# A change to a kernel

A Trainium2 kernel in raw Bass. Each change is traced through the code before it is run; then its result is given, and at the end why.

## The reference

~~~python
import numpy as np
import jax
import jax.numpy as jnp
def _softmax(x, axis=-1):
    return jax.nn.softmax(x, axis=axis)
def _gelu(x):
    return jax.nn.gelu(x, approximate=True)
def _silu(x):
    return jax.nn.silu(x)
def _sigmoid(x):
    return jax.nn.sigmoid(x)
def _layernorm(x, axis=-1, eps=1e-05):
    m = jnp.mean(x, axis=axis, keepdims=True)
    v = jnp.var(x, axis=axis, keepdims=True)
    return (x - m) / jnp.sqrt(v + eps)
def _scatter_add(tgt, idx, src, axis=0):
    return tgt.at[idx].add(src)
def _segment_sum(src, seg, n):
    return jax.ops.segment_sum(src, seg, n)
kernel_name = 'mk_seq_preln_d1_jaxref_r8_c82277'
def setup_inputs(seed: int=0):
    np.random.seed(seed)
    _w = jnp.asarray
    def _L0_attn_setup():
        import jax, jax.numpy as jnp
        import numpy as np
        D_ATT_IN = 128
        NUM_HEADS = 16
        D_Q = 64
        D_V = 64
        D_MODEL = 128
        def _trunc_normal(key, shape, std):
            return jax.random.truncated_normal(key, -3.0, 3.0, shape, dtype=jnp.float32) * std
        key = jax.random.key(seed)
        k_x, k_q, k_k, k_v, k_o = jax.random.split(key, 5)
        def init_w(k, out_f, in_f):
            s = np.sqrt(2.0 / (in_f + out_f))
            return _trunc_normal(k, (out_f, in_f), s)
        return {'in_features': jax.random.normal(k_x, (4, 256, D_ATT_IN), dtype=jnp.float32), 'w_q': init_w(k_q, NUM_HEADS * D_Q, D_ATT_IN), 'w_k': init_w(k_k, NUM_HEADS * D_Q, D_ATT_IN), 'w_v': init_w(k_v, NUM_HEADS * D_V, D_ATT_IN), 'w_o': init_w(k_o, D_MODEL, NUM_HEADS * D_V)}
    _L0_attn_in = _L0_attn_setup()
    def _L0_ffn_setup():
        import jax, jax.numpy as jnp
        import numpy as np
        E, K, D, H = (8, 2, 128, 256)
        B, S = (1, 128)
        def _grouped_swiglu(x_sorted, counts, w1, w2, w3):
            if hasattr(jax.lax, 'ragged_dot'):
                gs = counts.astype(jnp.int32)
                h = jax.nn.silu(jax.lax.ragged_dot(x_sorted, w1, gs)) * jax.lax.ragged_dot(x_sorted, w3, gs)
                return jax.lax.ragged_dot(h, w2, gs)
            pos = jnp.arange(x_sorted.shape[0])
            eid = jnp.searchsorted(jnp.cumsum(counts), pos, side='right')
            out = jnp.zeros((x_sorted.shape[0], w2.shape[-1]), x_sorted.dtype)
            for e in range(w1.shape[0]):
                xm = jnp.where((eid == e)[:, None], x_sorted, 0.0)
                he = jax.nn.silu(xm @ w1[e]) * (xm @ w3[e])
                out = out + he @ w2[e]
            return out
        key = jax.random.key(seed)
        k0, k1, k2, k3, k4 = jax.random.split(key, 5)
        sD = 1.0 / np.sqrt(D)
        sH = 1.0 / np.sqrt(H)
        return {'hidden_states': jax.random.normal(k0, (B, S, D), jnp.float32), 'gate_w': jax.random.normal(k1, (E, D), jnp.float32) * sD, 'w1': jax.random.normal(k2, (E, D, H), jnp.float32) * sD, 'w2': jax.random.normal(k3, (E, H, D), jnp.float32) * sH, 'w3': jax.random.normal(k4, (E, D, H), jnp.float32) * sD}
    _L0_ffn_in = _L0_ffn_setup()
    _d = {'L0_attn_in_features': _L0_attn_in['in_features'], 'L0_attn_w_q': _L0_attn_in['w_q'], 'L0_attn_w_k': _L0_attn_in['w_k'], 'L0_attn_w_v': _L0_attn_in['w_v'], 'L0_attn_w_o': _L0_attn_in['w_o'], 'L0_ffn_gate_w': _L0_ffn_in['gate_w'], 'L0_ffn_w1': _L0_ffn_in['w1'], 'L0_ffn_w2': _L0_ffn_in['w2'], 'L0_ffn_w3': _L0_ffn_in['w3']}
    _x0 = _d['L0_attn_in_features']
    _d['L0_attn_in_features'] = jax.random.normal(jax.random.fold_in(jax.random.key(seed), 1), (4, 1024, 128), dtype=_x0.dtype)
    del _x0
    return _d
def reference(L0_attn_in_features, L0_attn_w_q, L0_attn_w_k, L0_attn_w_v, L0_attn_w_o, L0_ffn_gate_w, L0_ffn_w1, L0_ffn_w2, L0_ffn_w3):
    def _L0_attn_ref(in_features, w_q, w_k, w_v, w_o):
        import jax, jax.numpy as jnp
        import numpy as np
        D_ATT_IN = 128
        NUM_HEADS = 16
        D_Q = 64
        D_V = 64
        D_MODEL = 128
        def _trunc_normal(key, shape, std):
            return jax.random.truncated_normal(key, -3.0, 3.0, shape, dtype=jnp.float32) * std
        q = jnp.einsum('oi,bsi->bso', w_q, in_features)
        k = jnp.einsum('oi,bsi->bso', w_k, in_features)
        v = jnp.einsum('oi,bsi->bso', w_v, in_features)
        s = in_features.shape[-2]
        scores = jnp.einsum('bqd,bkd->bqk', q, k) / jnp.sqrt(jnp.asarray(k.shape[-1], q.dtype))
        causal = jnp.tril(jnp.ones((s, s), dtype=bool))
        scores = jnp.where(causal[None, :, :], scores, -jnp.inf)
        att = jax.nn.softmax(scores, axis=-1)
        ctx = jnp.einsum('bqk,bkd->bqd', att, v)
        return jnp.einsum('oi,bsi->bso', w_o, ctx)
    def _L0_ffn_ref(hidden_states, gate_w, w1, w2, w3):
        import jax, jax.numpy as jnp
        import numpy as np
        E, K, D, H = (8, 2, 128, 256)
        B, S = (1, 128)
        def _grouped_swiglu(x_sorted, counts, w1, w2, w3):
            if hasattr(jax.lax, 'ragged_dot'):
                gs = counts.astype(jnp.int32)
                h = jax.nn.silu(jax.lax.ragged_dot(x_sorted, w1, gs)) * jax.lax.ragged_dot(x_sorted, w3, gs)
                return jax.lax.ragged_dot(h, w2, gs)
            pos = jnp.arange(x_sorted.shape[0])
            eid = jnp.searchsorted(jnp.cumsum(counts), pos, side='right')
            out = jnp.zeros((x_sorted.shape[0], w2.shape[-1]), x_sorted.dtype)
            for e in range(w1.shape[0]):
                xm = jnp.where((eid == e)[:, None], x_sorted, 0.0)
                he = jax.nn.silu(xm @ w1[e]) * (xm @ w3[e])
                out = out + he @ w2[e]
            return out
        x = hidden_states.reshape(-1, D)
        N = x.shape[0]
        scores = jax.nn.softmax(x @ gate_w.T, axis=-1)
        top_scores, sel = jax.lax.top_k(scores, K)
        sel_flat = sel.T.reshape(-1)
        scores_flat = top_scores.T.reshape(-1)
        order = jnp.argsort(sel_flat, stable=True)
        tok_sorted = order % N
        scores_sorted = scores_flat[order]
        counts = jnp.bincount(sel_flat, length=E)
        x_sorted = x[tok_sorted]
        y = _grouped_swiglu(x_sorted, counts, w1, w2, w3)
        weighted = y * scores_sorted[:, None]
        out = jnp.zeros((N, D), x.dtype).at[tok_sorted].add(weighted)
        return out.reshape(hidden_states.shape)
    x = L0_attn_in_features
    x = x + _L0_attn_ref(_layernorm(x, axis=-1), L0_attn_w_q, L0_attn_w_k, L0_attn_w_v, L0_attn_w_o)
    x = x + _L0_ffn_ref(_layernorm(x, axis=-1), L0_ffn_gate_w, L0_ffn_w1, L0_ffn_w2, L0_ffn_w3)
    return x
_drawn_inputs = setup_inputs
def setup_inputs(seed=0):
    import zlib
    import numpy as np
    out = dict(_drawn_inputs(seed))
    spreads = {}
    factors = {}
    for name, (base, spread) in spreads.items():
        noise = np.random.default_rng([zlib.crc32(name.encode()), seed]).standard_normal(out[name].shape)
        drawn = base * np.exp(spread * noise) if base else spread * noise
        out[name] = jnp.asarray(drawn.astype(out[name].dtype))
    for name, factor in factors.items():
        out[name] = (out[name] * factor).astype(out[name].dtype)
    return out
~~~

## The kernel

This version passes the check below. Parts that the changes do not touch are left out, as marked.

~~~python
from contextlib import ExitStack
import numpy as np
import concourse.bass as bass
from concourse import mybir
P = 128
B, S, D = 4, 1024, 128
E, H, K = 8, 256, 2
F_ATT = 1024
EPS = 1e-5
N_TOK = B * S
QT = S // P
N_TILES = B * QT
# ... lines 13 to 19 left out
assert sorted(ORDER) == list(range(N_TILES))
# ... lines 21 to 27 left out
ROW = D + 4
VG = D + E
COL_DEST, COL_W = D, D + 1
STRETCH = N_TOK + P
LANES = 8
OUT_LANES = 2 * LANES
MOST_TILES = (K * N_TOK + E * (P - 1)) // P
NT = MOST_TILES
LISTED = -(-NT // LANES) * LANES
SPARE = LISTED - K * N_TOK // P
HALF = 4
ROWS_HALF = K * P * sum(n for _, n in GROUPS[:HALF + 1])
# ... lines 40 to 43 left out
LEVELS = (HALF, FAR, len(GROUPS) - 1, len(GROUPS) - 1)
SEG = len(LEVELS) * E
NT1 = LISTED - NT0
assert (ROWS_HALF + E * (P - 1)) // P - NT0 <= NEAR
assert (K * P * sum(n for _, n in GROUPS[:FAR + 1]) + E * (P - 1)) // P <= LATER
assert GROUPS[-1][1] > SOWN
N_PARTS = 5
REST_AT = [8, 9, 10, 12, 14, 16, 18]
M0 = NT0 // LANES
XS_ROWS = E * STRETCH + SPARE * P
YB_ROWS = K * N_TOK + (E + SPARE) * P
MASK = -3.0e38
IN_RANGE = "counts add up to K * N_TOK, and the expert number of a list entry is clamped to E - 1"
WIDE = H // P * D
SET = 2 * H
LIST0 = 4
RING, AHEAD = 4, 3
LEAD, LAG = 4, 3
FIN = 4
SOW_LAG = 5
STORED = (K * P * (N_TILES - SOWN) + E * (P - 1)) // P
BY_PE = NT - STORED
NF = N_TILES // FIN
ZF = 8
# ... lines 68 to 74 stand in the diff
    return [(a, FIN)] if apart == 2 and c < NF - 1 else [(a, 2), (a + apart, 2)]
assert all(sorted(ORDER[c * FIN:(c + 1) * FIN]) == [n + i for n, z in pieces(c) for i in range(z)] for c in range(NF))
XT_LEAD, TV_LEAD, S_LEAD = 3, 2, 1
STAT1_GROUP, STAT1_EARLY = 4, 12
WARM, WARM_ON = 5, 8
NORM1_LEAD, NORM1_BY_DVE = 4, 8
PV_LAG, X1_LAG, NORM2_LAG = 1, 2, 3
ROUTE_LAG, RANK_LAG, WEIGH_LAG = 2, 3, 4
def build(nc, x, w_q, w_k, w_v, w_o, gate_w, w1, w2, w3, out):
    f32, bf16, f16 = mybir.dt.float32, mybir.dt.bfloat16, mybir.dt.float16
    i32, u32 = mybir.dt.int32, mybir.dt.uint32
    ALU, ACT, AX = mybir.AluOpType, mybir.ActivationFunctionType, mybir.AxisListType
    ds = bass.ds
    xs = nc.dram_tensor("expert_rows", (XS_ROWS, ROW), f32, kind="Internal").ap()
    yb = nc.dram_tensor("choice_rows", (YB_ROWS, D), f32, kind="Internal").ap()
    ctx = ExitStack()
    with ctx:
        def sb(name, shape, dt=f32):
            return ctx.enter_context(nc.sbuf_tensor(name, shape, dt))
        def pb(name):
            return ctx.enter_context(nc.psum_tensor(name, [P, 512], f32))
        def sem(name):
            return ctx.enter_context(nc.semaphore(name))
        X = sb("X", [P, N_TILES, VG])
# ... lines 99 to 103 left out
        gw_sb, gwc = sb("gw_sb", [E, D]), sb("gwc", [E, D])
# ... lines 105 to 108 left out
        before = sb("before", [P, P], f16)
# ... lines 110 to 113 left out
        dests = sb("dests", [P, N_TILES, K])
        xn = sb("xn", [P, 4, D])
# ... lines 116 to 131 left out
        rows = sb("rows", [P, ROWS_RING, K, ROW])
# ... lines 133 to 135 left out
        hot = sb("hot", [P, N_TILES, K, E], f16)
        counted = sb("counted", [P, NG + 1, 1 + MOST, E], f16)
        picked = sb("picked", [P, 2, MOST, K, E])
        slots = sb("slots", [P, N_TILES, K], u32)
# ... lines 140 to 151 left out
        padrows = sb("padrows", [P, E + SPARE, ROW])
# ... lines 153 to 155 left out
        ysb, ycol = sb("ysb", [P, OUT_LANES, D]), sb("ycol", [P, OUT_LANES, COL_W + 1 - COL_DEST])
# ... lines 157 to 159 left out
        yf = TLf[:, 0:ZF * K * FIN * D].rearrange("p (z k i d) -> p z k i d", z=ZF, k=K, i=FIN)
        assert ZF >= NF
# ... lines 162 to 164 left out
        x_head, x_next, x_mid, x_tail, x_far = sem("x_head"), sem("x_next"), sem("x_mid"), sem("x_tail"), sem("x_far")
        wqk_lo_in, wqk_hi_in, wv_in, wo_in, gw_in, w_in = sem("wqk_lo_in"), sem("wqk_hi_in"), sem("wv_in"), sem("wo_in"), sem("gw_in"), sem("w_in")
        const0, ident_rdy, consts, pads_rdy = sem("const0"), sem("ident_rdy"), sem("consts"), sem("pads_rdy")
        A_mm, woT_mm, M_mm, gwT_mm = sem("A_mm"), sem("woT_mm"), sem("M_mm"), sem("gwT_mm")
        A_rdy, M_rdy, gwT_rdy = sem("A_rdy"), sem("M_rdy"), sem("gwT_rdy")
        gsum_rdy, gmean_rdy, gwc_rdy = sem("gsum_rdy"), sem("gmean_rdy"), sem("gwc_rdy")
        MT_mm, MT_rdy, MG_mm, MG_rdy = sem("MT_mm"), sem("MT_rdy"), sem("MG_mm"), sem("MG_rdy")
        xg_rdy = sem("xg_rdy")
        sd1_rdy, nmr1_rdy, dtop_rdy = sem("sd1_rdy"), sem("nmr1_rdy"), sem("dtop_rdy")
        woT_lo_rdy, woT_hi_rdy = sem("woT_lo_rdy"), sem("woT_hi_rdy")
        bn1_rdy, mv1_rdy, ve1_rdy, rstd1_rdy = sem("bn1_rdy"), sem("mv1_rdy"), sem("ve1_rdy"), sem("rstd1_rdy")
        bn2_rdy, mv2_rdy, ve2_rdy, rstd2_rdy = sem("bn2_rdy"), sem("mv2_rdy"), sem("ve2_rdy"), sem("rstd2_rdy")
        xn_rdy, xx_mm, xx_ev, tl_mm, tl_ev = sem("xn_rdy"), sem("xx_mm"), sem("xx_ev"), sem("tl_mm"), sem("tl_ev")
        s_mm, max_rdy, p_rdy = sem("s_mm"), sem("max_rdy"), sem("p_rdy")
        pt_mm, pt_ev, pv_mm, rinv_rdy, x1_rdy = sem("pt_mm"), sem("pt_ev"), sem("pv_mm"), sem("rinv_rdy"), sem("x1_rdy")
        x2_rdy, top_rdy, topi_rdy = sem("x2_rdy"), sem("top_rdy"), sem("topi_rdy")
        dlog_rdy, elog_rdy, hot_rdy, chosen_rdy = sem("dlog_rdy"), sem("elog_rdy"), sem("hot_rdy"), sem("chosen_rdy")
        seen_rdy, rank_mm, place_rdy = sem("seen_rdy"), sem("rank_mm"), sem("place_rdy")
        esum_rdy, einv_rdy, row_rdy = sem("esum_rdy"), sem("einv_rdy"), sem("row_rdy")
        scattered = [sem(f"scattered{gr}") for gr in range(NG)]
        held = sem("held")
        listing, list_rdy, pad0_rdy, padded = sem("listing"), sem("list_rdy"), sem("pad0_rdy"), sem("padded")
        xt_in = [sem(f"xt_in{j}") for j in range(LANES)]
        y_out = [sem(f"y_out{q}") for q in range(OUT_LANES)]
        head_mm, step_mm, xT_rdy, sil_rdy, g_rdy = (
            sem("head_mm"), sem("step_mm"), sem("xT_rdy"), sem("sil_rdy"), sem("g_rdy"))
        ycol_rdy = sem("ycol_rdy")
        Wt_rdy, y_rdy = sem("Wt_rdy"), sem("y_rdy")
        y_zero, low_rdy, lowf_rdy, pick_rdy, sown_mm = (
            sem("y_zero"), sem("low_rdy"), sem("lowf_rdy"), sem("pick_rdy"), sem("sown_mm"))
# ... lines 195 to 204 stand in the diff
            return token_tile(u) % QT + 1
        def first_key(u):
            return token_tile(u) // QT * QT
        def chunks(u):
            return sum(-(-blocks(v) // 4) for v in range(u))
        def token_tile(u):
            return ORDER[u]
        def group_at(s, lag):
            return next((gr for gr, (a, n) in enumerate(GROUPS) if a + n - 1 + lag == s), None)
        def wait(eng, semaphore, count):
            if count > 0:
                eng.wait_ge(semaphore, count)
        def has_xx(s):
            return is_tile(s + XT_LEAD)
        def has_tl(s):
            return is_tile(s + TV_LEAD)
        def n_xx(s):
            return sum(has_xx(z) for z in range(-XT_LEAD, s + 1))
        def n_tl(s):
            return sum(has_tl(z) for z in range(-TV_LEAD, s + 1))
# ... lines 225 to 227 left out
        assert not any(wide(u) and u % 2 for u in range(N_TILES - XT_LEAD))
# ... lines 229 to 231 left out
        assert RANK_LAG <= LANES
        assert BY_PE <= len(pick) and STORED // OUT_LANES == (NT - 1) // OUT_LANES
        LAST = NF - 1
        yv = yb[0:K * N_TOK, :].rearrange("(k c p i) d -> p k c i d", k=K, c=NF, i=FIN)
# ... lines 236 to 240 left out
        LAST_TURN = NT - LEAD
        ACC = [bank[7], bank[6]]
        def sown_at(i):
            return (ACC[0], 0) if i < SOWN - 2 else (ACC[1], (i - SOWN + 2) * D)
# ... lines 245 to 250 left out
        assert pair_bank(LAST_TURN - 1) == 6 and pair_bank(LAST_TURN - 2) == 7 and STORED >= LAST_TURN - LAG
        assert all(pair_before(t) == t - RING for t in range(LANES, LAST_TURN + 1))
        def stores_in(eng, t0, t1):
            for q in range(OUT_LANES):
                if len(range(q, t1, OUT_LANES)) > len(range(q, t0, OUT_LANES)):
                    eng.wait_ge(y_out[q], 16 * len(range(q, t1, OUT_LANES)))
        def fetch_last(eng, k):
            eng.dma_start(yf[:, LAST, k, :, :], yv[:, k, LAST, :, :]).then_inc(yf_in[LAST], 16)
        def write_last(eng, h):
            n, z = pieces(LAST)[h]
            eng.wait_ge(last1, h + 1)
            eng.dma_start(ov[:, n:n + z, :], X[:, n:n + z, 0:D]).then_inc(out_done, 16)
        block = ctx.enter_context(nc.Block())
        @block.sync
        def _(sp):
            xv = x.rearrange("b (i p) d -> p b i d", p=P)
            Xv = X[:, :, 0:D].rearrange("p (b i) d -> p b i d", b=B)
            sp.dma_start(wo_sb, w_o).then_inc(wo_in, 16)
            H2 = HALF_QT // 2
            sp.dma_start(Xv[:, 0, 0:HALF_QT, :], xv[:, 0, 0:HALF_QT, :]).then_inc(x_head, 16)
            sp.dma_start(wv_sb, w_v.rearrange("(p c) i -> p c i", p=P)).then_inc(wv_in, 16)
            wqv, wkv = (w.rearrange("(p c) i -> p c i", p=P) for w in (w_q, w_k))
            for c, arrived in ((0, wqk_lo_in), (FC // 2, wqk_hi_in)):
                sp.dma_start(wq_sb[:, c:c + FC // 2, :], wqv[:, c:c + FC // 2, :]).then_inc(arrived, 16)
                sp.dma_start(wk_sb[:, c:c + FC // 2, :], wkv[:, c:c + FC // 2, :]).then_inc(arrived, 16)
            for i, arrived in ((0, x_next), (H2, x_mid)):
                for b, j in ((0, HALF_QT + i), (1, i)):
                    sp.dma_start(Xv[:, b, j:j + H2, :], xv[:, b, j:j + H2, :]).then_inc(arrived, 16)
            sp.dma_start(Xv[:, 1, HALF_QT:, :], xv[:, 1, HALF_QT:, :]).then_inc(x_tail, 16)
            sp.dma_start(Xv[:, 2, :, :], xv[:, 2, :, :]).then_inc(x_tail, 16)
            sp.dma_start(Xv[:, 3, :, :], xv[:, 3, :, :]).then_inc(x_far, 16)
            for half, w in enumerate((w1, w3)):
                sp.dma_start(We[:, :, half * H:(half + 1) * H], w.rearrange("e p h -> p e h")).then_inc(w_in, 16)
            sp.dma_start(w2_sb[:, :].rearrange("p (e d) -> p e d", d=D),
                         w2.rearrange("e (t p) d -> p (e t) d", p=P)).then_inc(w_in, 16)
# ... lines 286 to 293 stand in the diff
                    skip_runtime_bounds_check_because=IN_RANGE)
                for j, r in enumerate(firsts):
                    if isinstance(m, int) and m * LANES + j >= NT:
                        break
                    if not isinstance(m, int) or m >= 1:
                        sp.wait_ge(ycol_rdy, m * LANES + j - LANES + 1)
                    sp.dma_start(xt[:, j, :], xs[ds(r, P), :]).then_inc(xt_in[j], 16)
                    for e in range(j, len(pads), LANES):
                        sp.dma_start(xs[ds(pads[e], P), :], padrows[:, e, :]).then_inc(padded, 16)
                    if between:
                        after_load(m * LANES + j)
            def rows_of(groups):
                for gr in groups:
                    sp.wait_ge(scattered[gr], 16 * K * GROUPS[gr][1])
# ... lines 308 to 313 stand in the diff
            _, starts = nc.values_load_multi_w_load_instructions(
                pad0[0:1, :], engines=[sp.engine], min_val=0, max_val=XS_ROWS - P,
                skip_runtime_bounds_check_because=IN_RANGE)
            load(M0 - 1, starts)
            rows_of(range(HALF + 1, NG))
            sp.wait_ge(padded, 16 * (E + 1))
            sp.wait_ge(list_rdy, 2)
            def fetch(c):
                for k in range(K):
                    sp.dma_start(yf[:, c, k, :, :], yv[:, k, c, :, :]).then_inc(yf_in[c], 16)
            def write(c):
                sp.wait_ge(sum1, c + 1)
                for n, z in pieces(c):
                    sp.dma_start(ov[:, n:n + z, :], X[:, n:n + z, 0:D]).then_inc(out_done, 16)
            def after_load(t):
                if t == FETCH_AT[0]:
                    for q in range(OUT_LANES):
                        sp.wait_ge(y_out[q], 16 * len(range(q, NT0 + NEAR, OUT_LANES)))
                if t in FETCH_AT:
                    fetch(FETCH_AT.index(t))
            with sp.Fori(M0, FETCH_AT[0] // LANES) as m:
# ... lines 335 to 337 left out
            for c in range(N_SOON):
                write(c)
            stores_in(sp, 0, LATER)
            for c in range(N_EARLY, LAST):
                fetch(c)
            stores_in(sp, LATER, STORED)
            fetch_last(sp, 0)
            write_last(sp, 0)
            sp.wait_ge(out_done, 16 * sum(len(pieces(c)) for c in range(NF)))
        @block.gpsimd
        def _(pool):
# ... lines 349 to 361 left out
            def pad_constants():
                nc.gpsimd.memset(padrows[:, :, :], 0.0).then_inc(const0, 1)
                pool.wait_ge(const0, 2)
                nc.gpsimd.iota(padrows[:, :, COL_DEST].bitcast(u32), [[P, E + SPARE]], base=K * N_TOK,
# ... lines 366 to 378 left out
            def routing_constants():
                for k in range(K):
                    D_ = dests[:, :, k].bitcast(u32)
                    for c in (0, NF - 1):
                        n = CHUNKS[c][0]
                        nc.gpsimd.iota(D_[:, n:n + FIN], [[1, FIN]], base=k * N_TOK + c * FIN * P,
                                       channel_multiplier=FIN).then_inc(pads_rdy, 1)
                    for c in range(1, NF - 1, 2):
                        n = CHUNKS[c][0]
                        nc.gpsimd.iota(D_[:, n:n + 2 * FIN].rearrange("p (h c j) -> p h c j", h=2, c=2),
                                       [[2, 2], [FIN * P, 2], [1, 2]], base=k * N_TOK + c * FIN * P,
                                       channel_multiplier=FIN).then_inc(pads_rdy, 1)
# ... lines 391 to 394 left out
                nc.gpsimd.iota(place_of_tok[:, :, :], [[1, SOWN], [FIN, P]], base=LAST * FIN * P + FIN - SOWN, channel_multiplier=0,
                               allow_small_or_imprecise_dtypes=True).then_inc(pads_rdy, 1)
                nc.gpsimd.iota(iotat[:, :], [[1, LISTED]], base=0, channel_multiplier=0,
                               allow_small_or_imprecise_dtypes=True).then_inc(pads_rdy, 1)
                nc.gpsimd.memset(zeros[:, :], 0.0).then_inc(pads_rdy, 1)
                nc.gpsimd.memset(cum[:, :], 0.0).then_inc(pads_rdy, 1)
                nc.gpsimd.memset(taken[:, :], 0.0).then_inc(pads_rdy, 1)
                nc.gpsimd.memset(base[:, :], 0.0).then_inc(pads_rdy, 1)
                nc.gpsimd.memset(wcol[:, 0:LIST0].bitcast(f32), 0.0).then_inc(pads_rdy, 1)
                nc.gpsimd.memset(rows[:, :, :, D:ROW], 0.0).then_inc(pads_rdy, 1)
            def scatter(gr, u, k):
                if (u, k) == (GROUPS[gr][0], 0):
                    pool.wait_ge(row_rdy, gr + 1)
                nc.gpsimd.indirect_dma_start(
                    xs, bass.IndirectOffsetOnAxis(ap=slots[:, u, k:k + 1], axis=0),
                    rows[:, u % ROWS_RING, k, :], None).then_inc(scattered[gr], 16)
            def store(r, q):
                pool.wait_ge(y_rdy, r * OUT_LANES + q + 1)
                if not isinstance(r, int):
                    pool.sem_inc(held, 1)
                    pool.wait_ge(step_mm, r * OUT_LANES + q + 2 + LAG)
# ... lines 416 to 422 stand in the diff
            rstd_1(0)
            routing_constants()
            for u0 in range(STAT1_GROUP, STAT1_EARLY, STAT1_GROUP):
                rstd_1(u0)
            def await_rows(gr):
                a, n = GROUPS[gr]
                waiting.extend((gr, v, k) for v in range(a, a + n) for k in range(K))
            for s in range(N_TILES):
                u = s + STAT1_EARLY
                if is_tile(u) and u % STAT1_GROUP == STAT1_GROUP - 1:
                    rstd_1(u - STAT1_GROUP + 1)
                if waiting and (not wide(s) or s >= LAST_WIDE):
                    pool.wait_ge(xx_ev, n_xx(s))
                    scatter(*waiting.pop(0))
                if is_tile(s - X1_LAG):
                    rstd_2(s - X1_LAG)
                if group_at(s, WEIGH_LAG) is not None:
                    await_rows(group_at(s, WEIGH_LAG))
                if waiting:
                    pool.wait_ge(pt_ev, chunks(s + 1))
                    scatter(*waiting.pop(0))
                if waiting and is_tile(s + 1) and not wide(s):
                    pool.wait_ge(p_rdy, s + 2)
                    scatter(*waiting.pop(0))
            rstd_2(N_TILES - X1_LAG)
            scatter(*waiting.pop(0))
            rstd_2(N_TILES - 1)
            def after_tile(n):
                pool.wait_ge(step_mm, 1 + DMAS[0] * n // DMAS[1])
            turn = len(waiting)
            await_rows(NG - 1)
            for n in range(turn):
                after_tile(n)
                scatter(*waiting.pop(0))
            stored = 0
            for n in range(turn, turn + len(waiting) + NT0):
                after_tile(n)
                if (n - turn) % 5 in (0, 2) and waiting:
# ... lines 461 to 467 stand in the diff
                for q in range(OUT_LANES):
                    store(r, q)
            for t in range((REST_OF[0] - 1) * OUT_LANES, STORED):
                store(t // OUT_LANES, t % OUT_LANES)
        @block.tensor
        def _(pe):
            mm = nc.tensor.matmul
            def transposes(s):
                wait(pe, xx_ev, n_xx(s - 1))
                u = s + XT_LEAD
                pe.wait_ge(xn_rdy, u + 1)
                nc.tensor.transpose(pX[:, 0:P], xn[:, u % 4, :], identf[:, :]).then_inc(xx_mm, 1)
            def scores(u):
                if wide(u) and u % 2:
                    pe.wait_ge(xx_ev, N_TILES)
                k0, w = first_key(u), blocks(u) * P
                mm(pS[u % 2][:, w - P:w], identb[:, :], maskb[:, :], start=True, stop=True)
                pe.wait_ge(tl_ev, n_tl(u - TV_LEAD))
# ... lines 486 to 514 left out
            def ranks(gr):
# ... lines 516 to 529 left out
                assert STRETCH % P == 0
# ... lines 531 to 535 left out
            def weigh(u):
                pe.wait_ge(pt_ev, chunks(u + 1))
                if u < N_TILES - 1:
                    wait(pe, x1_rdy, u)
# ... lines 540 to 543 left out
            def sow(t):
# ... lines 545 to 547 left out
                for i in range(SOWN):
                    a, at = sown_at(i)
                    o = mm(a[:, at:at + D], pick[n][:, i * P:(i + 1) * P], ysb[:, t % OUT_LANES, :],
# ... lines 551 to 588 left out
            def turn_head(h):
                for n in range(2):
                    pe.wait_ge(xt_in[2 * h + n], 16)
                    i = nc.tensor.transpose(bank[h][:, n * P:(n + 1) * P], xt[:, 2 * h + n, 0:D], identf[:, :])
                i.then_inc(head_mm, 1)
            def up(m, j):
# ... lines 595 to 597 left out
                if isinstance(m, int) and t == RING - 1:
                    pe.wait_ge(x1_rdy, N_TILES)
# ... lines 600 to 602 left out
            def pair(m, j, w):
# ... lines 604 to 606 left out
                if static and used is None:
                    pe.wait_ge(*((xT_rdy, 2 * t + 2) if t < 2 else (x1_rdy, N_TILES - 1) if b is pO else (place_rdy, NG)))
                elif static and used < LAG:
                    pe.wait_ge(xT_rdy, used + LEAD + 1)
                else:
                    pe.wait_ge(y_rdy, used - LAG + 1)
                if not static or t < LAST_TURN:
                    n = (j + LEAD) % LANES
                    pe.wait_ge(xt_in[n], 16 * (m + (j + LEAD) // LANES + 1))
                    i = nc.tensor.transpose(b[:, 0:P], xt[:, n, 0:D], identf[:, :])
                if not static or t >= LAG:
                    pe.wait_ge(g_rdy, t - LAG + 1)
                    for c in range(H // P):
                        i = mm(b[:, P:P + D], g[:, (j - LAG) % RING, c * P:(c + 1) * P], w2_sb[:, ds(w + c * D, D)],
# ... lines 621 to 627 left out
            def step(m, j, w):
# ... lines 629 to 633 left out
                pair(m, j, w[LIST0 + j - LAG])
# ... lines 635 to 676 left out
            for j in range(NT - (M_TILES - 1) * LANES):
                step(M_TILES - 1, j, w)
            for t in range(NT - LAG, NT):
                pair(*divmod(t + LAG, LANES), w[LIST0 + t % LANES])
                if t - 2 >= STORED:
                    sow(t - 2)
            sow(NT - 2)
            sow(NT - 1)
        @block.scalar
        def _(act):
# ... lines 687 to 691 left out
            def norm1(u):
                act.wait_ge(nmr1_rdy, (u - NORM1_BY_DVE) // STAT1_GROUP + 1)
                wait(act, xx_mm, n_xx(u - 4 - XT_LEAD) if u >= 4 else 0)
                copy(xn[:, u % 4, :], X[:, token_tile(u), 0:D], ACT.Identity, bias=nmr1[:, u:u + 1],
                     scale=rstd1[:, u:u + 1]).then_inc(xn_rdy, 1)
            def out_tl(s):
# ... lines 698 to 701 left out
                copy(X[:, token_tile(u), D:], projected(s)[:, P + VG:P + VG + E], ACT.Copy, scale=sd1[:, u:u + 1]).then_inc(xg_rdy, 1)
# ... lines 703 to 727 left out
            for s in range(-XT_LEAD, LAST_SLOT + 1):
# ... lines 729 to 736 left out
                if s >= N_TILES:
                    stage(*divmod(s - N_TILES + AHEAD, LANES), w[s - N_TILES + AHEAD])
# ... lines 739 to 776 left out
            last = NT - (M_TILES - 1) * LANES
# ... lines 778 to 783 left out
            for c in range(N_SOON, N_LATER):
                act.wait_ge(sum1, c + 1)
                for n, z in pieces(c):
                    act.dma_start(ov[:, n:n + z, :], X[:, n:n + z, 0:D]).then_inc(out_done, 16)
            write_last(act, 1)
        @block.vector
        def _(dve):
            v = nc.vector
            def stats1(u):
                v.bn_stats(bn1[:, u, :], X[:, token_tile(u), 0:D]).then_inc(bn1_rdy, 1)
# ... lines 794 to 796 left out
            def variance1(u0):
                t = slice(u0, u0 + STAT1_GROUP)
                dve.wait_ge(mv1_rdy, u0 + STAT1_GROUP)
                v.tensor_scalar(ve1[:, t], mv1[:, t, 1], EPS, None, ALU.add).then_inc(ve1_rdy, 1)
            def norm1(u):
                dve.wait_ge(rstd1_rdy, u // STAT1_GROUP + 1)
                wait(dve, xx_mm, n_xx(u - 4 - XT_LEAD) if u >= 4 else 0)
                v.tensor_scalar(xn[:, u % 4, :], X[:, token_tile(u), 0:D], mv1[:, u, 0:1], rstd1[:, u:u + 1],
# ... lines 805 to 814 left out
            def maximum(u):
                dve.wait_ge(s_mm, u + 1)
                v.tensor_reduce(negmax[:, u:u + 1], pS[u % 2][:, 0:blocks(u) * P], AX.X, ALU.max,
# ... lines 818 to 821 left out
            def attend(u):
# ... lines 823 to 825 left out
                v.scalar_tensor_tensor(out=X[:, token_tile(u), :], in0=weighed(u), scalar=rinv[:, u:u + 1],
                                       in1=X[:, token_tile(u), :], op0=ALU.mult, op1=ALU.add).then_inc(x1_rdy, 1)
            def stats2(u):
                dve.wait_ge(x1_rdy, u + 1)
                v.bn_stats(bn2[:, u, :], X[:, token_tile(u), 0:D]).then_inc(bn2_rdy, 1)
# ... lines 831 to 833 left out
            def variance2(u):
                dve.wait_ge(mv2_rdy, u + 1)
                v.tensor_scalar(ve2[:, u:u + 1], mv2[:, u, 1:2], EPS, None, ALU.add).then_inc(ve2_rdy, 1)
            def norm2(u):
                dve.wait_ge(rstd2_rdy, u + 1)
                gr = GROUPS_OF.get(u - ROWS_RING)
                if gr is not None and u - ROWS_RING == GROUPS[gr][0]:
                    dve.wait_ge(scattered[gr], 16 * K * GROUPS[gr][1])
                v.tensor_scalar(rows[:, u % ROWS_RING, :, 0:D],
                                X[:, token_tile(u):token_tile(u) + 1, 0:D].to_broadcast([P, K, D]),
                                mv2[:, u, 0:1], rstd2[:, u:u + 1], ALU.subtract, ALU.mult).then_inc(x2_rdy, 1)
            def top_values(u):
                dve.wait_ge(x1_rdy, u + 1)
                v.max(top[:, u, :], X[:, token_tile(u), D:]).then_inc(top_rdy, 1)
            def top_experts(u):
                dve.wait_ge(top_rdy, u + 1)
                v.max_index(topi[:, u, :], top[:, u, :], X[:, token_tile(u), D:]).then_inc(topi_rdy, 1)
            def route(gr):
# ... lines 852 to 854 left out
                v.tensor_tensor(hot[:, t, :, :], topi[:, t, 0:K].unsqueeze(3).to_broadcast([P, n, K, E]),
                                iota8[:, :].unsqueeze(1).unsqueeze(1).to_broadcast([P, n, K, E]),
# ... lines 857 to 860 left out
                v.tensor_tensor(counted[:, gr, 1:1 + n, :], hot[:, t, 0, :], hot[:, t, 1, :], ALU.add).then_inc(chosen_rdy, 1)
                wait(dve, seen_rdy, gr)
                dve.wait_ge(chosen_rdy, gr + 1)
                with nc.allow_low_precision("whole numbers of at most 295, exact in float16"):
                    v.tensor_reduce(counted[:, gr + 1, 0, :], counted[:, gr, 0:1 + n, :].rearrange("p a e -> p e a"), AX.X,
                                    ALU.add).then_inc(seen_rdy, 1)
# ... lines 867 to 873 left out
            def places(gr):
                a, n = GROUPS[gr]
                dve.wait_ge(rank_mm, gr + 1)
                if gr in LEVELS:
                    link(v.tensor_tensor(cnt[:, NL - 1 if gr == NG - 1 else LEVELS.index(gr), :],
# ... lines 879 to 882 left out
                v.tensor_tensor(picked[:, gr % 2, 0:n, :, :], hot[:, a:a + n, :, :],
                                RANKS[:, 0:n * E].rearrange("p (a e) -> p a e", a=n).unsqueeze(2).to_broadcast([P, n, K, E]),
                                ALU.mult).then_inc(place_rdy, 1)
            def place_rows(gr):
# ... lines 887 to 894 left out
                with nc.allow_low_precision("row numbers, exact in float32"):
                    v.tensor_reduce(slots[:, t, :], picked[:, gr % 2, 0:n, :, :], AX.X, ALU.add)
            def weigh_rows(gr):
# ... lines 898 to 901 left out
                v.tensor_reduce(esum[:, t], elog[:, t, :], AX.X, ALU.add).then_inc(esum_rdy, 1)
# ... lines 903 to 905 left out
                v.tensor_tensor(rows[:, r, :, COL_W], elog[:, t, 0:K], einv[:, t].unsqueeze(2).to_broadcast([P, n, K]),
# ... lines 907 to 912 left out
            def whole_tiles(l, above):
                link(v.tensor_scalar(cnti[:, 0:l + 1, :], cnt[:, 0:l + 1, :], float(above), None, ALU.add))
# ... lines 915 to 929 left out
            def experts_of(t, segments):
                n, m = t.stop - t.start, len(segments)
                v.tensor_reduce(e_of[:, t], past[:, 0:n * m].rearrange("p (t e) -> p t e", e=m), AX.X, ALU.add)
            def jumped(t, segments):
                n, m = t.stop - t.start, len(segments)
                link(v.tensor_reduce(s_of[:, t], pasts[:, 0:n * m].rearrange("p (t e) -> p t e", e=m), AX.X, ALU.add))
            def places_of(t, first):
# ... lines 937 to 939 left out
                link(v.scalar_tensor_tensor(out=i_of[:, t], in0=s_of[:, t], scalar=first[:, 0:1],
                                            in1=iotat[:, 0:n], op0=ALU.add, op1=ALU.add))
                link(v.tensor_scalar(r_of[:, t], i_of[:, t], float(P), None, ALU.mult))
                v.scalar_tensor_tensor(out=row0[:, t], in0=e_of[:, t], scalar=float(STRETCH), in1=r_of[:, t],
                                       op0=ALU.mult, op1=ALU.add).then_inc(list_rdy, 1)
            def list_full(part):
# ... lines 946 to 948 left out
                elif part == 1:
                    link(v.tensor_tensor_scan(cum[:, 1:E + 1], ntf[:, 0, :], zeros[:, 0:E], 0.0, ALU.add, ALU.add))
# ... lines 951 to 961 left out
            def list_rest(part):
                t, segments = slice(NT0, LISTED), range(SEG)
                if part == 0:
                    v.tensor_tensor(pad0[:, :], cnt[:, NL - 1, :], stretch0[0:1, :], ALU.add).then_inc(pad0_rdy, 1)
                    whole_tiles(NL - 1, P - 1)
                elif part == 1:
# ... lines 968 to 970 left out
                    link(v.tensor_tensor_scan(cum[:, 1:], new[:, :], zeros[:, :], 0.0, ALU.add, ALU.add))
# ... lines 972 to 979 left out
                else:
                    for n in range(1, NL):
                        link(v.scalar_tensor_tensor(
                            out=e_of[:, t], in0=past[:, :].rearrange("p (t e) -> p t e", e=SEG)[:, :, n * E - 1],
                            scalar=float(-E), in1=e_of[:, t], op0=ALU.mult, op1=ALU.add))
# ... lines 985 to 989 left out
            def keep_places(r, q):
                if not isinstance(r, int) or r >= 1:
                    dve.wait_ge(y_out[q], 16 * r)
                v.tensor_copy(ycol[:, q, :], xt[:, q % LANES, COL_DEST:COL_W + 1]).then_inc(ycol_rdy, 1)
            def out_pair(r, q):
                t = r * OUT_LANES + q
                b = bank[pair_bank(t if isinstance(r, int) else OUT_LANES + q % RING)]
                dve.wait_ge(step_mm, t + 1)
                if not isinstance(r, int) or t < LAST_TURN:
                    v.tensor_copy(xT[:, (q + LEAD) % RING, :], b[:, 0:P]).then_inc(xT_rdy, 1)
                    keep_places(r + (q + LEAD) // OUT_LANES, (q + LEAD) % OUT_LANES)
                if not isinstance(r, int) or t >= LAG:
                    n = (q - LAG) % OUT_LANES
                    v.tensor_scalar(ysb[:, n, :], b[:, P:P + D], ycol[:, n, 1:2], None, ALU.mult).then_inc(y_rdy, 1)
# ... lines 1004 to 1007 left out
            def low_places():
                q = STORED % OUT_LANES
                dve.wait_ge(ycol_rdy, NT)
                v.tensor_scalar(lowi[:, :], ycol[:, q:q + BY_PE, 0].bitcast(u32), N_TOK - 1, None,
# ... lines 1012 to 1019 left out
            def tile_step(r, q):
                def of(q):
                    return r * (OUT_LANES // LANES) + q // LANES, q % LANES
                out_pair(r, q)
# ... lines 1024 to 1031 left out
            v.tensor_reduce(gsum[:, :], gw_sb[:, :], AX.X, ALU.add).then_inc(gsum_rdy, 1)
            dve.wait_ge(gsum_rdy, 1)
            v.tensor_scalar(gmean[:, :], gsum[:, :], 1.0 / D, None, ALU.mult).then_inc(gmean_rdy, 1)
# ... lines 1035 to 1053 left out
            for s in range(0, N_TILES):
# ... lines 1055 to 1105 left out
                part = s - (GROUPS[HALF][0] + GROUPS[HALF][1] - 1 + RANK_LAG)
# ... lines 1107 to 1119 left out
                for n in range(2):
                    keep_places(0, 2 * h + n)
            norm2(u - 2)
            top_values(u - 1)
            top_experts(u - 1)
            end_of(u)
            top_values(u)
            top_experts(u)
            route(gr)
            tile_step(0, 0)
            norm2(u - 1)
            tile_step(0, 1)
            norm2(u)
            spread(gr)
            tile_step(0, 2)
            places(gr)
            place_rows(gr)
            tile_step(0, 3)
            weigh_rows(gr)
# ... lines 1139 to 1153 stand in the diff
                    list_rest(REST_AT.index(t))
            with dve.Fori(1, (NT0 + NEAR) // OUT_LANES) as r:
                for q in range(LAG, OUT_LANES + LAG):
# ... lines 1157 to 1178 stand in the diff
                v.tensor_tensor(X[:, n1 + i, 0:D], X[:, n1 + i, 0:D], ACC[0][:, i * D:(i + 1) * D],
                                ALU.add).then_inc(sum2, 1)
            v.tensor_tensor(X[:, N_TILES - 2:, 0:D], X[:, N_TILES - 2:, 0:D],
                            ACC[1][:, 0:2 * D].rearrange("p (n d) -> p n d", d=D), ALU.add).then_inc(sum2, 1)
            dve.wait_ge(yf_in[LAST], 16 * K)
            for h, (n, z) in enumerate(pieces(LAST)):
                at = n - CHUNKS[LAST][0]
                dve.wait_ge(sum2, min(SOWN - 2, 1) if h == 0 else SOWN - 1)
                v.tensor_tensor(X[:, n:n + z, 0:D], X[:, n:n + z, 0:D], yf[:, LAST, 0, at:at + z, :],
                                ALU.add).then_inc(last0, 1)
                dve.wait_ge(last0, h + 1)
                v.tensor_tensor(X[:, n:n + z, 0:D], X[:, n:n + z, 0:D], yf[:, LAST, 1, at:at + z, :],
                                ALU.add).then_inc(last1, 1)
_INS = ["L0_attn_in_features", "L0_attn_w_q", "L0_attn_w_k", "L0_attn_w_v", "L0_attn_w_o",
        "L0_ffn_gate_w", "L0_ffn_w1", "L0_ffn_w2", "L0_ffn_w3"]
_OUT = (B, S, D)
def kernel(**inputs):
    import concourse.bacc as bacc
# ... lines 1197 to 1207 left out
~~~

## The check

Each version is built for the chip and then run in the instruction-level simulator with its race detector on. The run must end, and the outputs must be finite and agree with the reference within bounds. A version can fail by a data race, a semaphore race, a deadlock, NaN or inf, wrong values, a read of memory that it has not written, or a refusal by the build. The simulator fills memory that was never written with NaN and refuses most reads of bytes that still belong to an earlier tile.

## Change 1, to the kernel above

~~~diff
--- before.py
+++ after.py
@@ -68,7 +68,7 @@
 CHUNKS = [(0, 2), (4, 4), (6, 4), (12, 4), (14, 4), (20, 4), (22, 4), (28, 2)]
 N_EARLY, N_LATER = 5, 7
 FETCH_AT = [66, 67, 68, 69, 70]
-N_SOON, ADD_AT = 3, [59, 61, 63]
+N_SOON, ADD_AT = 5, [59, 61, 63, 65, 67]
 REST_OF = (STORED // OUT_LANES, STORED % OUT_LANES)
 def pieces(c):
     a, apart = CHUNKS[c]
@@ -195,10 +195,13 @@
         sum2, last0, last1 = sem("sum2"), sem("last0"), sem("last1")
         assert NF - N_EARLY == LAG
         yf_in = [sem(f"yf_in{j}") for j in range(ZF)]
-        sum0, sum1, out_done = sem("sum0"), sem("sum1"), sem("out_done")
+        y_base, sum1, out_done = sem("y_base"), sem("sum1"), sem("out_done")
         N_DESTS = 2 + (NF - 2) // 2
         N_CONST, N_PADS, M_TILES = 6, 11 + K * N_DESTS, LISTED // LANES
         ov = out.rearrange("b (i p) d -> p (b i) d", p=P)
+        ZERO_ROWS = (E + SPARE) * P
+        ZERO_AT = range(N_TOK, YB_ROWS, ZERO_ROWS)
+        assert (YB_ROWS - N_TOK) % ZERO_ROWS == 0
         def is_tile(u):
             return 0 <= u < N_TILES
         def blocks(u):
@@ -286,8 +289,17 @@
             sp.wait_ge(pads_rdy, N_PADS)
             sp.dma_start(xs[E * STRETCH:XS_ROWS, :].rearrange("(j p) c -> p j c", p=P),
                          padrows[:, E:, :]).then_inc(padded, 16)
-            for k in range(K):
-                sp.dma_start(yv[:, k, LAST, :, :], padrows[:, 0:FIN, 0:D]).then_inc(y_zero, 16)
+            sp.dma_start(yv[:, 0, LAST, :, :], padrows[:, 0:FIN, 0:D]).then_inc(y_zero, 16)
+            for n in ZERO_AT:
+                sp.dma_start(yb[n:n + ZERO_ROWS, :].rearrange("(j p) d -> p j d", p=P),
+                             padrows[:, :, 0:D]).then_inc(y_zero, 16)
+            def lay_residual(c):
+                sp.wait_ge(x1_rdy, (c + 1) * FIN)
+                for n, z in pieces(c):
+                    i = 0 if n == CHUNKS[c][0] else 2
+                    sp.dma_start(yv[:, 0, c, i:i + z, :], X[:, n:n + z, 0:D]).then_inc(y_base, 16)
+            for c in range(HALF + 1):
+                lay_residual(c)
             def load(m, pads=(), between=False):
                 _, firsts = nc.values_load_multi_w_load_instructions(
                     row0[0:1, ds(m * LANES, LANES)], engines=[sp.engine], min_val=0, max_val=XS_ROWS - P,
@@ -308,6 +320,8 @@
             rows_of(range(HALF + 1))
             sp.wait_ge(list_rdy, 1)
             load(0)
+            for c in range(HALF + 1, LAST):
+                lay_residual(c)
             with sp.Fori(1, M0 - 1) as m:
                 load(m)
             sp.wait_ge(pad0_rdy, 1)
@@ -416,7 +430,7 @@
                     pool.sem_inc(held, 1)
                 nc.gpsimd.indirect_dma_start(
                     yb, bass.IndirectOffsetOnAxis(ap=ycol[:, q, 0:1].bitcast(u32), axis=0),
-                    ysb[:, q, :], None).then_inc(y_out[q], 16)
+                    ysb[:, q, :], None, compute_op=ALU.add).then_inc(y_out[q], 16)
             waiting = []
             pad_constants()
             mask_constants()
@@ -461,7 +475,8 @@
                     scatter(*waiting.pop(0))
                 elif stored < NT0:
                     if stored == 0:
-                        pool.wait_ge(y_zero, 16 * K)
+                        pool.wait_ge(y_zero, 16 * (1 + len(ZERO_AT)))
+                        pool.wait_ge(y_base, 16 * sum(len(pieces(c)) for c in range(LAST)))
                     store(stored // OUT_LANES, stored % OUT_LANES)
                     stored += 1
             with pool.Fori(NT0 // OUT_LANES, REST_OF[0] - 1) as r:
@@ -1139,15 +1154,12 @@
             for j in range(4, LANES):
                 tile_step(0, j)
             pairs = X[:, :, 0:D].rearrange("p (n t) d -> p n t d", t=2)
-            def add_choice(c, k):
+            def add_choices(c):
                 a, apart = CHUNKS[c]
                 Xc = pairs[:, a // 2:a // 2 + apart // 2 + 1:apart // 2, :, :]
-                if k == 0:
-                    dve.wait_ge(yf_in[c], 16 * K)
-                else:
-                    dve.wait_ge(sum0, c + 1)
-                v.tensor_tensor(Xc, Xc, yf[:, c, k, :, :].rearrange("p (n t) d -> p n t d", t=2),
-                                ALU.add).then_inc([sum0, sum1][k], 1)
+                dve.wait_ge(yf_in[c], 16 * K)
+                y0, y1 = (yf[:, c, k, :, :].rearrange("p (n t) d -> p n t d", t=2) for k in range(K))
+                v.tensor_tensor(Xc, y0, y1, ALU.add).then_inc(sum1, 1)
             for t in range(LANES, OUT_LANES + LAG):
                 tile_step(0, t)
                 if t in REST_AT:
@@ -1157,22 +1169,17 @@
                     tile_step(r, q)
             for t in range(NT0 + NEAR + LAG, NT):
                 tile_step(t // OUT_LANES, t % OUT_LANES)
-                for k in range(K):
-                    if t - k in ADD_AT:
-                        add_choice(ADD_AT.index(t - k), k)
+                if t in ADD_AT:
+                    add_choices(ADD_AT.index(t))
                 if t == NT - LEAD - 1:
                     low_places()
                 for n in range(2):
                     if STORED <= STORED + 2 * (t - NT + LEAD) + n < NT:
                         picks(STORED + 2 * (t - NT + LEAD) + n)
-            out_pair(*divmod(NT, OUT_LANES))
-            add_choice(N_SOON, 0)
-            out_pair(*divmod(NT + 1, OUT_LANES))
-            add_choice(N_SOON, 1)
-            out_pair(*divmod(NT + 2, OUT_LANES))
-            for c in range(N_SOON + 1, LAST):
-                for k in range(K):
-                    add_choice(c, k)
+            for t in range(NT, NT + LAG):
+                out_pair(*divmod(t, OUT_LANES))
+            for c in range(N_SOON, LAST):
+                add_choices(c)
             n1 = N_TILES - SOWN
             dve.wait_ge(sown_mm, 1)
             for i in range(SOWN - 2):
~~~

### Trace

1. The diff, hunk by hunk.
   - `N_SOON` goes from 3 to 5, and `ADD_AT` gains turns 65 and 67.
   - Semaphore `sum0` is replaced by `y_base`. `ZERO_ROWS`, `ZERO_AT` and an assert are added.
   - SP: zeroing of `yb` for `LAST` with k = 0, then three blocks from row N_TOK upward. `lay_residual(c)` copies `X` to `yv[:, 0, c]`, for c = 0..4 before `load(0)` and c = 5, 6 after it.
   - Pool: the store to `yb` accumulates (`compute_op=ALU.add`). The first store waits for larger `y_zero` and `y_base` counts.
   - DVE: `add_choice` (two adds into X) becomes `add_choices` (`X = y0 + y1`). The schedule of turns and the tail changes.

2. Constants. MOST_TILES = (8192 + 1016) // 128 = 71, so NT = 71, LISTED = 72 and SPARE = 8. ZERO_ROWS = 16 * 128 = 2048 and YB_ROWS = 8192 + 2048 = 10240. (10240 - 4096) % 2048 = 0, so the assert holds. ZERO_AT is 4096, 6144, 8192.

3. Is every row that the accumulate reads written first?
   - Chunks 0..6 of k = 0 are rows 0..3583, laid by the residual. Chunk 7 is rows 3584..4095, zeroed by the first DMA. Rows 4096..10239 are covered by the three blocks.
   - The union is all 10240 rows, with no overlap.
   - The source `padrows[:, :, 0:D]` is [128, 16, 128] and matches `"(j p) d -> p j d"` of 2048 rows. The memset zeroes it. The iota touches only column D, outside 0:D. SP waits `pads_rdy` >= N_PADS first.

4. Does the residual land in the right row?
   - Chunk 0 has one piece (0, 4), so i = 0..3.
   - Chunk 1, (4, 4), has pieces (4, 2) and (8, 2), with i = 0 and i = 2.
   - The routing iota over tiles 4..11 gives offset 2h + 512c + j. Tile 4 gets i = 0 of chunk 1, tile 6 gets i = 0 of chunk 2 and tile 8 gets i = 2 of chunk 1, in agreement.
   - Chunk 6, (22, 4), gives (22, 2) and (26, 2), in the same pattern.
   - The row in the chunk is p * 4 + i by `"(k c p i)"`, and `channel_multiplier=FIN` says the same.

5. Is X final when it is copied? `attend` writes `X[:, token_tile(u), :]` and increments `x1_rdy` on that instruction. SP waits (c + 1) * 4. The assert on `sorted(ORDER[c * FIN:(c + 1) * FIN])` makes those the tiles of chunk c. The wait covers the last writer. Later printed uses of columns 0:D before the sums (`stats2`, `norm2`) only read.

6. Counts before the first accumulate.
   - `y_zero`: 1 + 3 DMAs of 16 make 64, and the wait is 16 * (1 + 3) = 64.
   - `y_base`: pieces are 1 + 6 * 2 = 13, giving 208, and the wait is 208.
   - Both are full totals, so no partial mix of completions can satisfy them. The Trainium skill's DMA page warns that an accumulate reads its destination and writes it later with nothing holding the bytes, so the initial writes must have landed. The two waits precede store 0 on Pool, and every later store follows them in Pool's stream.

7. Could two accumulates in flight touch one row? The same page says duplicates within one DMA lose additions and that overlapping accumulates lose writes.
   - Real rows carry one destination per (token, choice). k = 0 uses rows below 4096 and k = 1 those above.
   - Pad rows take destinations from an iota with step P over 16 columns from base 8192. The channel multiplier is on an omitted line. The old plain stores already scattered several lanes in flight, and `YB_ROWS` provides exactly 16 * 128 pad rows. Their values go through weight column zero.
   - No shown path gives a live row two writers.

8. Accumulate legality. The instruction is issued by GpSimd, so by software descriptor generation, the route that the skill requires for accumulation. Source and destination are both f32, so there is no cast.

9. Does the new SP order block anything?
   - Waits for `x1_rdy` 4, 8, .., 20 come before `load(0)`, which itself needs groups 0..4 scattered. Then 24 and 28 come before load 8. From SP, `attend` in the attention phase needs only the inputs that SP issued earlier.
   - PE in `up` at t = 3 waits `x1_rdy` >= 32 in any case, and the first tiles are all in `load(0)`. Loads of m >= 1 come after 28, which needs nothing from them. Pool's wait for 208 needs only these SP copies. No cycle arises.

10. DVE turns.
    - `add_choices(0)` at turn 59 waits for fetch 0, issued after load 66. Load 66 needs `ycol_rdy` >= 59. LEAD is 4, so turn 59 has already kept place 63, count 64.
    - For c = 4 at turn 67, fetch 4 follows load 70, which needs `ycol_rdy` >= 63. That count is reached by turn 58.
    - The `y_out` waits before fetch 0 cover tiles below NT0 + NEAR. The static DVE loop starts at NT0 + NEAR + LAG and already held turn 59, so those `y_rdy` increments are earlier.
    - Turn 66 runs `low_places`, needing `ycol_rdy` 71. Turn 66 keeps tile 70, so the count is met.

11. SP then runs `write(0..4)`, waiting `sum1` up to 5, which DVE reaches at turn 67. PE's transposes need loads up to 70, all issued before. Next come fetches 5 and 6. DVE adds them after turn 73, when the `y_rdy` increments are all out. Of chunks 0..6, ACT now writes only chunks 5 and 6, waiting for 6 and 7. Chunks 0..6 are each written once, so the `out_done` total stands.

12. Removed waits. `sum0` ordered the two adds on X, and now one instruction does both. It overwrites X. Is the read by `lay_residual` finished? The chain is `y_base`, Pool's store, `y_out`, SP's fetch, `yf_in`, then DVE. It holds for c = 0 and for c = 6. The operands X, y0 and y1 are [P, 2, 2, 128], with two SBUF inputs that both start at partition 0.

13. Values. For chunks 0..6, y0 holds x1 + w0·e0 and y1 holds w1·e1, so X is the full sum with the residual once. Chunk 7 keeps zero bases, and X plus PSUM plus both choices is added as before. The residual enters once there too.

14. Fetches 0..4 overlap stores of later tiles. The set of rows per tile is unchanged, and accumulation reads only the rows it writes. The later tiles hold other tokens by the printed `LEVELS` asserts. Whether the simulator's detector sees an indirect accumulate by exact rows is not stated by the skill.

15. Weighing. Coverage, counts, layout and liveness all close. The riskiest access is the first accumulating scatter onto freshly laid `yb` rows. It is closed by `pool.wait_ge(y_base, ...)` with 208, next to the `y_zero` wait of 64. The remaining doubt is how the tools treat accumulating scatters in flight together. The forecast is a pass.

Verdict before the run: it passes the check (chance of passing: 80 in 100).

### Result

The version passed the check. It also gave the right result on a Trainium2 chip.

## Why change 1 passed

A near version produced NaN or inf:

~~~text
NonfiniteError: choice_rows has 65536 nan elements, 100%
~~~

From that version to this one (the hunks that bear on the fault; 4 others are left out):

~~~diff
--- before.py
+++ after.py
@@ -196,8 +196,11 @@
         assert NF - N_EARLY == LAG
         yf_in = [sem(f"yf_in{j}") for j in range(ZF)]
-        sum0, sum1, out_done = sem("sum0"), sem("sum1"), sem("out_done")
+        y_base, sum1, out_done = sem("y_base"), sem("sum1"), sem("out_done")
         N_DESTS = 2 + (NF - 2) // 2
         N_CONST, N_PADS, M_TILES = 6, 11 + K * N_DESTS, LISTED // LANES
         ov = out.rearrange("b (i p) d -> p (b i) d", p=P)
+        ZERO_ROWS = (E + SPARE) * P
+        ZERO_AT = range(N_TOK, YB_ROWS, ZERO_ROWS)
+        assert (YB_ROWS - N_TOK) % ZERO_ROWS == 0
         def is_tile(u):
             return 0 <= u < N_TILES
@@ -287,6 +290,15 @@
             sp.dma_start(xs[E * STRETCH:XS_ROWS, :].rearrange("(j p) c -> p j c", p=P),
                          padrows[:, E:, :]).then_inc(padded, 16)
-            for k in range(K):
-                sp.dma_start(yv[:, k, LAST, :, :], padrows[:, 0:FIN, 0:D]).then_inc(y_zero, 16)
+            sp.dma_start(yv[:, 0, LAST, :, :], padrows[:, 0:FIN, 0:D]).then_inc(y_zero, 16)
+            for n in ZERO_AT:
+                sp.dma_start(yb[n:n + ZERO_ROWS, :].rearrange("(j p) d -> p j d", p=P),
+                             padrows[:, :, 0:D]).then_inc(y_zero, 16)
+            def lay_residual(c):
+                sp.wait_ge(x1_rdy, (c + 1) * FIN)
+                for n, z in pieces(c):
+                    i = 0 if n == CHUNKS[c][0] else 2
+                    sp.dma_start(yv[:, 0, c, i:i + z, :], X[:, n:n + z, 0:D]).then_inc(y_base, 16)
+            for c in range(HALF + 1):
+                lay_residual(c)
             def load(m, pads=(), between=False):
                 _, firsts = nc.values_load_multi_w_load_instructions(
@@ -309,4 +321,6 @@
             sp.wait_ge(list_rdy, 1)
             load(0)
+            for c in range(HALF + 1, LAST):
+                lay_residual(c)
             with sp.Fori(1, M0 - 1) as m:
                 load(m)
@@ -462,5 +476,6 @@
                 elif stored < NT0:
                     if stored == 0:
-                        pool.wait_ge(y_zero, 16 * K)
+                        pool.wait_ge(y_zero, 16 * (1 + len(ZERO_AT)))
+                        pool.wait_ge(y_base, 16 * sum(len(pieces(c)) for c in range(LAST)))
                     store(stored // OUT_LANES, stored % OUT_LANES)
                     stored += 1
~~~

The change turns each store to `yb` into a read-modify-write through `compute_op=ALU.add`, so every destination row needs a landed value first. That is the easiest place to break.

`lay_residual` writes chunks 0..6 of k = 0, rows 0..3583. One zeroing DMA covers rows 3584..4095, and the `ZERO_AT` blocks at 4096, 6144 and 8192 cover the rest up to 10240. Before store 0, Pool waits for `y_zero` >= 64 and `y_base` >= 208, the full totals of 4 and 13 DMAs.

The near version already accumulates: the store line is not among the printed hunks, which are those that bear on the fault. It zeroes only chunk `LAST` for each k and waits `16 * K`. Chunks 0..6 of both halves and the pad rows have no first value. The simulator fills such memory with NaN, and NaN plus a number stays NaN.

The message's 65536 elements equal 128 * 4 * 128, one `yv[:, k, c, :, :]` fetch. The finding is therefore likely at a chunk's fetch into `yf`, not at the store. All of them being NaN fits a chunk that was never laid.

The deciding rule comes from the Trainium skill's DMA page and the check. An accumulating DMA reads its destination, and an unwritten float32 DRAM destination, as `yb` is here, reads as NaN in the simulator. The near version on a chip: not run.

The trace in hindsight. The forecast was right. Steps 3 and 6 decided it: coverage of all 10240 rows, and waits of 64 and 208 before the first store. The near version's NaN confirms that coverage is the critical point. 

Step 12 correctly orders the overwrite of X after the residual copy. Step 7 rested on the left-out channel multiplier of the pad iota, and partly on what the old stores did. Step 14 left the detector's view of accumulating scatters open, and its claim about tokens leans on asserts whose `NEAR` and `LATER` values are not printed. The pass settles those doubts for the simulator. The right result on the chip supports the change there as well.

To carry over. When a scattered DMA store is changed to accumulate, list every row it can name, pad rows included. Check that each has a landed initial write covered by a full-count wait before the first accumulate is issued.
